# A change to a kernel

A Trainium2 kernel in raw Bass. Each change is traced through the code before it is run; then its result is given, and at the end why.

## The inputs

From the reference program:

~~~python
kernel_name = 'mk_decoder_preln_d2_seqx_r8_58d4a9'
~~~

The reference program's inputs, by name, type and shape:

~~~text
x: float32 [4, 512, 128]
ctx_1024: float32 [4, 32, 128]
fside_BxSxS2_0: float32 [4, 512, 32]
mask_Bx1xS2_ik0: int32 [4, 1, 32]
mask_BxSxS2_ik1: int32 [4, 512, 32]
L0_attn_w_qkv: float32 [128, 384]
L0_attn_wo: float32 [128, 128]
L0_attn_lambda_q1: float32 [8]
L0_attn_lambda_q2: float32 [8]
L0_attn_lambda_k1: float32 [8]
L0_attn_lambda_k2: float32 [8]
L0_attn_norm_w: float32 [16, 8]
L0_ffn_gate_w: float32 [8, 128]
L0_ffn_gate_up_proj: float32 [8, 128, 256]
L0_ffn_down_proj: float32 [8, 128, 128]
L1_attn_Wq: float32 [128, 1024]
L1_attn_Wk: float32 [128, 256]
L1_attn_Wv: float32 [128, 256]
L1_attn_Wo: float32 [1024, 128]
L1_xattn_wq_k: float32 [128, 128]
L1_xattn_wq_b: float32 [128]
L1_xattn_wk_k: float32 [128, 128]
L1_xattn_wk_b: float32 [128]
L1_xattn_wv_k: float32 [128, 128]
L1_xattn_wv_b: float32 [128]
L1_xattn_wo_k: float32 [128, 128]
L1_xattn_wo_b: float32 [128]
L1_ffn_wg_red: float32 [16, 128]
L1_ffn_wg: float32 [8, 16]
L1_ffn_w1: float32 [8, 128, 512]
L1_ffn_b1: float32 [8, 512]
L1_ffn_w2: float32 [8, 512, 128]
L1_ffn_b2: float32 [8, 128]
~~~

## The kernel

This version passes the check below. Parts that the changes do not touch are left out, as marked.

~~~python
from contextlib import ExitStack
import concourse.bass as bass
from concourse import mybir
F32 = mybir.dt.float32
BF16 = mybir.dt.bfloat16
I32 = mybir.dt.int32
ALU = mybir.AluOpType
ACT = mybir.ActivationFunctionType
AX_X = mybir.AxisListType.X
P = 128
B, S, D = 4, 512, 128
SB = S // P
# ... lines 13 to 23 left out
def wait(eng, sem, value):
    if isinstance(value, int) and value <= 0:
        return
    eng.wait_ge(sem, value)
def spread(ap, axis, n):
    ap = ap.unsqueeze(axis)
    shape = list(ap.shape)
    shape[axis] = n
    return ap.broadcast_to(shape)
class Scope:
# ... lines 34 to 40 left out
    def sb(self, name, shape, dt=F32):
        return self.ctx.enter_context(self.nc.sbuf_tensor(f"{self.prefix}_{name}", shape, dt))
    def ps(self, name, shape, dt=F32):
        return self.ctx.enter_context(self.nc.psum_tensor(f"{self.prefix}_{name}", shape, dt))
# ... lines 45 to 56 left out
class LayerNorm:
    EPS = 1e-5
    def __init__(self, sc, g, psum, rows=None, tag="ln"):
# ... lines 60 to 77 left out
    def gpsimd(self, pool, batches=range(B)):
        for b in batches:
            t = slice(SB * b, SB * b + SB)
# ... lines 81 to 98 left out
    def scalar(self, act, batches=range(B)):
        for b in batches:
            act.wait_ge(self.turned, b + 1)
            act.activation(self.g.XT[:, b * S:(b + 1) * S], self.psum[b % len(self.psum)][:, :], ACT.Copy
                           ).then_inc(self.xt, 1)
    def vector_copy(self, dve, b):
        dve.wait_ge(self.turned, b + 1)
        dve.tensor_copy(self.g.XT[:, b * S:(b + 1) * S], self.psum[b % len(self.psum)][:, :]).then_inc(self.xt, 1)
# ... lines 107 to 128 left out
def stage_project0(nc, g, dram, out):
    with ExitStack() as ctx:
        sc = Scope(nc, ctx, "p0")
        bank = [sc.ps(f"bank{i}", [P, 512]) for i in range(2)]
        ln = LayerNorm(sc, g, [sc.ps(f"ln{i}", [P, 512]) for i in range(2)])
# ... lines 134 to 147 left out
        def placements(n, which, part):
            buf = {"hi": hi, "mid": mid, "lo": lo}[part]
            tok, slots, col = {"q": (g.q_tok, Q_SLOTS, 0), "k": (g.k_tok, K_SLOTS, D)}[which]
            units = slice(QUADS * (n // SB), QUADS * (n // SB) + QUADS)
            dst = tok[:, units, n % SB, :].rearrange("p g (j s d) -> p g j s d", s=W0 // HALF, d=HALF)
            src = buf[:, n % 2, col:col + D].rearrange("p (g j d) -> p g j d", g=QUADS, d=HALF)
            return [(dst[:, :, :, s0:s0 + step * (count - 1) + 1:step, :], spread(src, 3, count))
# ... lines 155 to 159 left out
        def _(sp):
# ... lines 161 to 169 left out
            for n in ("wk", "wv", "wq", "wo"):
# ... lines 171 to 179 left out
        def _(pool):
# ... lines 181 to 186 left out
            pool.tensor_copy(g.ident16[:, :], g.ident[:, :]).then_inc(const, 1)
# ... lines 188 to 221 left out
        def _(pe):
# ... lines 223 to 225 left out
            for n in range(NT):
# ... lines 227 to 230 left out
                pe.matmul(bank[n % 2][:, 0:3 * D], g.XT[:, n * P:(n + 1) * P], wqkv[:, :],
# ... lines 232 to 263 left out
def stage_attention0(nc, g):
    with ExitStack() as ctx:
        sc = Scope(nc, ctx, "a0")
        rows = [sc.ps(f"rows{i}", [P, 2, S]) for i in range(2)]
        turned = [sc.ps(f"turned{i}", [P, S]) for i in range(3)]
        acc = sc.ps("acc", [P, S])
        rows16 = [r[:, 0, :].bitcast(BF16) for r in rows]
        turned16 = [t[:, :].bitcast(BF16) for t in turned]
        qk = [sc.sb(f"qk{i}", [P, 2, S], BF16) for i in range(3)]
        q2 = [sc.sb(f"q2{i}", [P, S], BF16) for i in range(2)]
        qs = [sc.sb(f"qs{i}", [P, SB, 4 * W0], BF16) for i in range(2)]
        probs = sc.sb("probs", [P, 8, S])
        HW = HD0 + 1
        vg = [sc.sb(f"vg{i}", [P, SB, 2, 32]) for i in range(2)]
        nmax = [sc.sb(f"nmax{i}", [P, SB, 4]) for i in range(2)]
        left = sc.sb("left", [P, SB, 4])
        none = sc.sb("none", [P, SB, 4])
        o_sb = sc.sb("o_sb", [P, S])
# ... lines 282 to 284 left out
        both = sc.sb("both", [P, 2, SB, 2, HD0])
# ... lines 286 to 300 left out
        diag = sc.sb("diag", [P, B, SB, D])
# ... lines 302 to 320 left out
        N = UNITS
        SIX = 6
        CHAIN = 9
        LOOPED = (4, N - 4)
        def run(eng, body):
            first, rounds = 7, (N - 1 - 7) // SIX
            for i in range(-1, first):
                body(i, 0)
            with eng.Fori(0, rounds) as r:
                for u in range(SIX):
                    body(first + u, r)
            for i in range(first + SIX * rounds, N + 3):
# ... lines 333 to 358 left out
        def _(sp):
# ... lines 360 to 368 left out
            for t in range(SB):
                sp.dma_start(diag[KEYS * t:KEYS * t + KEYS, :, t, :],
# ... lines 371 to 375 left out
        def _(pe):
# ... lines 377 to 387 left out
            def row_pair(at, what, i, r):
# ... lines 389 to 393 left out
                for jj in range(2):
                    j = (p % 2) * 2 + jj
                    q = slice(32 * j, 32 * j + 32)
# ... lines 397 to 399 left out
            def qk_turn(i, r):
                n = row_item(i, ("turn", 0))
                wait(pe, row_out, n - 1 + ROWS * r)
                for half, tok in enumerate((g.q_tok, g.k_tok)):
                    for t in range(SB):
                        last = pe.transpose(rows16[n % 2][:, half * S + t * P:half * S + (t + 1) * P],
                                            tok[:, i + 1 + SIX * r, t, :], g.ident16[:, :])
                last.then_inc(row_in, 1)
            def turn_tile(i, r, k):
# ... lines 409 to 413 left out
                q = slice(32 * j, 32 * j + 32)
# ... lines 415 to 424 left out
            def shift_turn(i, r):
# ... lines 426 to 428 left out
                for t in range(SB):
                    last = pe.transpose(turned16[n % 3][:, t * P:(t + 1) * P], qs[i % 2][:, t, :], g.ident16[:, :])
# ... lines 431 to 450 left out
            def logits_of(b):
                ln.ready(pe, b)
                for t in range(SB):
                    n = SB * b + t
                    last = pe.matmul(own[b][:, t * KEYS:(t + 1) * KEYS], g.XT[:, n * P:(n + 1) * P],
                                     g.ctx_t[:, KEYS * b:KEYS * b + KEYS], start=True, stop=True)
                last.then_inc(s_lg, 1)
            def cross_of(b):
# ... lines 459 to 466 left out
                pe.matmul(c_out[b % 2], cwt[:, b, :], diag[:, b].rearrange("p t d -> p (t d)"), start=True, stop=True
# ... lines 468 to 524 left out
        def _(dve):
# ... lines 526 to 528 left out
            dve.reduce_sum(lams[:, 0:2], lamp[:, :, :], AX_X).then_inc(lam, 1)
# ... lines 530 to 533 left out
            def pair_max(i, n, r, p):
                dve.wait_ge(row_in, n + 1 + ROWS * r)
                dve.tensor_reduce(nmax[i % 2][:, p // 2, (p % 2) * 2:(p % 2) * 2 + 2], rows[n % 2][:, :, :], AX_X,
# ... lines 537 to 559 left out
            def soften(b):
                dve.wait_ge(s_lg, b + 1)
                dve.wait_ge(s_bias, 1)
                dve.scalar_tensor_tensor(out=cw[:, b], in0=own[b][:, 0:SB * KEYS].rearrange("p (t k) -> p t k", k=KEYS),
                                         scalar=float(D) ** -0.5, in1=spread(bias[:, b, :], 1, SB), op0=ALU.mult,
                                         op1=ALU.add).then_inc(s_l1, 1)
                dve.wait_ge(s_l1, b + 1)
                dve.tensor_reduce(cmax[:, b, :], cw[:, b], AX_X, ALU.max, negate=True).then_inc(s_nm, 1)
                dve.wait_ge(s_nm, b + 1)
                dve.tensor_tensor(cw[:, b], cw[:, b], spread(cmax[:, b, :], 2, KEYS), ALU.add).then_inc(s_z, 1)
            def cross_sum(b):
                dve.wait_ge(s_e, b + 1)
                dve.reduce_sum(csum[:, b, :], cw[:, b], AX_X).then_inc(s_sum, 1)
# ... lines 573 to 594 left out
            def last_pair():
# ... lines 596 to 601 left out
                link(dve.tensor_tensor(o_n[:, :, :, :], o, spread(rsum[:, :, :], 3, HD0), ALU.mult))
# ... lines 603 to 606 left out
                link(dve.reduce_sum(ms[:, :], sq[:, :, :], AX_X))
# ... lines 608 to 610 left out
                link(dve.tensor_tensor(pairs, pairs, spread(rms[:, :], 2, HD0), ALU.mult))
                for u in range(2):
                    n = N - 2 + u
                    last = dve.tensor_tensor(cat[:, n // QUADS, :, n % QUADS, :].rearrange("p d (h t) -> p h t d", t=SB),
                                             both[:, :, :, u, :], spread(nw[:, n, :, :], 2, SB), ALU.mult)
# ... lines 616 to 640 left out
        def _(act):
            act.wait_ge(lam, 2)
            act.activation(lams[:, 2:4], lams[:, 0:2], ACT.Exp).then_inc(lam, 1)
# ... lines 644 to 646 left out
            def body(i, r):
                if has_out(i) and not has_turn(i):
                    copy_acc(i, r)
                for what, k in turn_items(i):
# ... lines 651 to 654 left out
                    if what == "exp":
# ... lines 656 to 658 left out
                        act.activation(probs[:, (tb % 2) * 4 + j, :], turned[n % 3][:, :], ACT.Exp,
# ... lines 660 to 665 left out
                    else:
                        act.activation(q2[i % 2][:, :], turned16[n % 3][:, 0:S], ACT.Copy).then_inc(turn_out, 1)
            run(act, body)
            def cross_exp(b):
                act.wait_ge(s_z, b + 1)
                act.activation(cw[:, b], cw[:, b], ACT.Exp).then_inc(s_e, 1)
# ... lines 672 to 687 left out
        def _(pool):
# ... lines 689 to 701 left out
            def body(i, r):
                if has_row(i):
# ... lines 704 to 715 left out
                    pool.tensor_tensor(v[:, :, :, SHIFT], nmax[u][:, :, :], none[:, :, :], ALU.add).then_inc(cut, 1)
                    pool.wait_ge(cut, base + 2)
                    pool.tensor_tensor(left[:, :, :], nmax[u][:, :, :], v[:, :, :, SHIFT],
# ... lines 719 to 724 left out
                if has_out(i) and i < N + 1:
# ... lines 726 to 733 left out
                    pool.tensor_tensor(o_n[:, :, :, :], o, spread(rsum[:, :, :], 3, HD0), ALU.mult).then_inc(used, 1)
# ... lines 735 to 738 left out
                if i == 1:
                    pool.memset(diag[:, :, :, :], 0.0).then_inc(zero, 1)
# ... lines 741 to 747 left out
                if has_norm(i) and i < N + 2:
# ... lines 749 to 764 left out
                    pool.tensor_tensor(pairs, pairs, spread(rms[:, :], 2, HD0), ALU.mult).then_inc(pc, 1)
                    pool.wait_ge(pc, base + 9)
                    pool.wait_ge(nws, 2)
                    for u in range(2):
                        n = 2 * m + u + SIX * r
                        dst = cat[:, n // QUADS, :, n % QUADS, :] if isinstance(n, int) else by_unit[:, n, :, :]
                        last = pool.tensor_tensor(dst.rearrange("p d (h t) -> p h t d", t=SB),
                                                  both[:, :, :, u, :], spread(nw[:, n, :, :], 2, SB), ALU.mult)
# ... lines 773 to 779 left out
class Router:
    def __init__(self, sc, g):
# ... lines 782 to 786 left out
        self.score = sc.sb("rt_score", [P, NT])
# ... lines 788 to 790 left out
    def scalar(self, act):
        act.wait_ge(self.shifted, 1)
        act.activation(self.p[:, :, :], self.p[:, :, :], ACT.Exp).then_inc(self.exp, 1)
    def softmax(self, dve, link, logits):
        dve.wait_ge(self.logit_s, 1)
        link(dve.tensor_reduce(self.v[:, :], logits, AX_X, ALU.max, negate=True))
        dve.tensor_tensor(self.p[:, :, :], logits, spread(self.v[:, :], 2, E), ALU.add).then_inc(self.shifted, 1)
        dve.wait_ge(self.exp, 1)
        link(dve.reduce_sum(self.v[:, :], self.p[:, :, :], AX_X))
        link(dve.reciprocal(self.v[:, :], self.v[:, :]))
        link(dve.tensor_tensor(self.p[:, :, :], self.p[:, :, :], spread(self.v[:, :], 2, E), ALU.mult))
    def first_largest(self, dve, link, p, score, pick):
        link(dve.tensor_reduce(score[:, :], p, AX_X, ALU.max))
        link(dve.tensor_tensor(self.t[:, :, :], p, spread(score[:, :], 2, E), ALU.is_equal))
        link(dve.tensor_tensor(self.t[:, :, :], self.t[:, :, :], spread(self.g.rank[:, :], 1, NT), ALU.mult))
        link(dve.tensor_reduce(self.v[:, :], self.t[:, :, :], AX_X, ALU.max))
        link(dve.tensor_tensor(pick[:, :, :], self.t[:, :, :], spread(self.v[:, :], 2, E), ALU.is_equal))
    def top2(self, dve, logits, eps):
        link = Chain(dve, self.chain)
        self.softmax(dve, link, logits)
        one, two = self.pick
        self.first_largest(dve, link, self.p[:, :, :], self.score, one)
        link(dve.scalar_tensor_tensor(out=two[:, :, :], in0=one[:, :, :], scalar=-2.0, in1=self.p[:, :, :],
                                      op0=ALU.mult, op1=ALU.add))
        self.first_largest(dve, link, two[:, :, :], self.score, two)
        link(dve.tensor_tensor(one[:, :, :], one[:, :, :], two[:, :, :], ALU.add))
        link(dve.tensor_tensor(self.p[:, :, :], self.p[:, :, :], one[:, :, :], ALU.mult))
        for last in (False, True):
            link(dve.reduce_sum(self.v[:, :], self.p[:, :, :], AX_X))
            link(dve.tensor_scalar(self.v[:, :], self.v[:, :], eps, None, ALU.add))
            link(dve.reciprocal(self.v[:, :], self.v[:, :]))
            if not last:
                link(dve.tensor_tensor(self.p[:, :, :], self.p[:, :, :], spread(self.v[:, :], 2, E), ALU.mult))
        dve.tensor_tensor(self.route[:, :, :].rearrange("p e n -> p n e"), self.p[:, :, :],
                          spread(self.v[:, :], 2, E), ALU.mult).then_inc(self.done, 1)
    def top1(self, dve, logits):
        link = Chain(dve, self.chain)
        self.softmax(dve, link, logits)
        self.first_largest(dve, link, self.p[:, :, :], self.score, self.pick[0])
        dve.tensor_tensor(self.route[:, :, :].rearrange("p e n -> p n e"), self.pick[0][:, :, :],
                          spread(self.score[:, :], 2, E), ALU.mult).then_inc(self.done, 1)
def stage_mixture0(nc, g):
    with ExitStack() as ctx:
        sc = Scope(nc, ctx, "m0")
        route_ps = sc.ps("route_logits", [P, 512])
        rt = Router(sc, g)
        gate = [sc.ps(f"gate{i}", [P, S]) for i in range(2)]
        up = [sc.ps(f"up{i}", [P, S]) for i in range(2)]
        down = [sc.ps(f"down{i}", [P, SB, D]) for i in range(2)]
        wgu, wdn, w_in = g.m0_wgu, g.m0_wdn, g.m0_in
        silu = [sc.sb(f"silu{i}", [P, S]) for i in range(2)]
        hid = [sc.sb(f"hid{i}", [P, S]) for i in range(2)]
# ... lines 843 to 852 left out
        def _(sp):
            def body(r, first):
                for u in range(2):
                    if first:
# ... lines 857 to 863 left out
        def _(pe):
            def route_logits():
                for n in range(NT):
                    last = pe.matmul(route_ps[:, n * E:(n + 1) * E], g.XT[:, n * P:(n + 1) * P], g.gwt[:, :],
# ... lines 868 to 877 left out
            def body(r, first):
                for u in range(2 * B):
# ... lines 880 to 885 left out
                    for half, dst in ((0, gate[k]), (1, up[k])):
                        last = pe.matmul(dst[:, :], wgu[u // B][:, half * D:(half + 1) * D],
                                         g.XT[:, b * S:(b + 1) * S], start=True, stop=True)
                    last.then_inc(s_gu, 1)
                    if first and u == 0:
                        route_logits()
                    else:
                        down_of(t - 1, (u - 1) % (2 * B))
            run(pe, body)
            down_of(T - 1, 2 * B - 1)
        @block.scalar
        def _(act):
            def body(r, first):
                for u in range(2 * B):
                    t = 2 * B * r + u
                    act.wait_ge(s_gu, t + 1)
                    wait(act, s_h, t - 1)
                    act.activation(silu[u % 2][:, :], gate[u % 2][:, :], ACT.Silu).then_inc(s_silu, 1)
                    if first and u == 0:
                        rt.scalar(act)
            run(act, body)
        @block.vector
        def _(dve):
            def add(t, e, u):
                dve.wait_ge(s_dn, t + 1)
                for i in range(SB):
                    n = SB * (u % B) + i
                    x = g.X[:, n, :]
                    last = dve.scalar_tensor_tensor(out=x, in0=down[u % 2][:, i, :], scalar=rt.route[:, e, n:n + 1],
                                                    in1=x, op0=ALU.mult, op1=ALU.add)
                last.then_inc(s_x, 1)
            def body(r, first):
                for u in range(2 * B):
                    t = 2 * B * r + u
                    dve.wait_ge(s_silu, t + 1)
                    wait(dve, s_dn, t - 1)
                    dve.tensor_tensor(hid[u % 2][:, :], silu[u % 2][:, :], up[u % 2][:, :],
                                      ALU.mult).then_inc(s_h, 1)
                    if first and u == 0:
                        rt.top2(dve, route_ps[:, 0:NT * E].rearrange("p (n e) -> p n e", e=E), 1e-9)
                        dve.wait_ge(rt.done, 1)
                    else:
                        add(t - 1, 2 * r + (u - 1) // B, (u - 1) % (2 * B))
            run(dve, body)
            add(T - 1, E - 1, 2 * B - 1)
        @block.gpsimd
        def _(pool):
            pool.memset(blank[:, :, :], 0.0).then_inc(blank_s, 1)
            pool.dma_start(g.m1_wgr[:, :], g.dram["L1_ffn_wg_red"]).then_inc(small_in, 16)
            pool.dma_start(g.m1_wg[:, :], g.dram["L1_ffn_wg"]).then_inc(small_in, 16)
            pool.dma_start(g.m1_b1r[:, :], g.dram["L1_ffn_b1"].rearrange("e (f p) -> (e f) p", p=P)
                           ).then_inc(small_in, 16)
            pool.dma_start(g.m1_b2[:, :, :].rearrange("p e d -> p (e d)"),
                           g.dram["L1_ffn_b2"].rearrange("e d -> (e d)").unsqueeze(0).broadcast_to([P, E * D])
                           ).then_inc(small_in, 16)
            pool.wait_ge(blank_s, 1)
            for k in range(SLOTS1 // BLANK):
                if k:
                    pool.wait_ge(blank_d, 16 * k)
                pool.iota(blank[:, :, D], pattern=[[1, BLANK // P]], base=NT * P + k * BLANK,
                          channel_multiplier=BLANK // P, allow_small_or_imprecise_dtypes=True).then_inc(blank_s, 1)
                pool.wait_ge(blank_s, k + 2)
                pool.dma_start(g.m1_xs_d[k * BLANK:(k + 1) * BLANK, :].rearrange("(p a) d -> p a d", p=P),
                               blank[:, :, :]).then_inc(blank_d, 16)
            pool.memset(g.m1_ones16[:, :], 1.0).then_inc(hm, 1)
            pool.wait_ge(hm, 1)
            pool.affine_select(out=g.m1_below[:, :], in_=g.m1_ones16[:, :], compare_op=ALU.is_ge, fill=0.0, base=-1,
                               pattern=[[1, P]], channel_multiplier=-1).then_inc(hm, 1)
            pool.iota(g.m1_nth[:, :], pattern=[[1, TILES1]], base=0, channel_multiplier=0,
                      allow_small_or_imprecise_dtypes=True).then_inc(hm, 1)
            pool.iota(g.m1_which[:, :], pattern=[[1, E]], base=0, channel_multiplier=0,
                      allow_small_or_imprecise_dtypes=True).then_inc(hm, 1)
            pool.iota(g.m1_cnt[:, :], pattern=[[REGION, E]], base=0, channel_multiplier=0,
                      allow_small_or_imprecise_dtypes=True).then_inc(hm, 1)
            pool.iota(g.m1_xe[:, :, D], pattern=[[P, NT]], base=0, channel_multiplier=1,
                      allow_small_or_imprecise_dtypes=True).then_inc(hm, 1)
            pool.wait_ge(small_in, 16 * 4)
            pool.wait_ge(hm, 6)
            pool.wait_ge(blank_d, 16 * (SLOTS1 // BLANK))
HQ, HKV, HD1 = 16, 4, 64
GROUP = HQ // HKV
UNITS1 = B * HKV
# ... lines 968 to 973 stand in the diff
        score = [sc.ps(f"score{i}", [P, 2, S]) for i in range(2)]
        turn = [sc.ps(f"turn{i}", [P, S]) for i in range(2)]
        acc = sc.ps("acc", [P, S])
        misc = sc.ps("misc", [P, S])
        ln = LayerNorm(sc, g, turn)
        LAG, RING = 3, 4
        wv = sc.sb("wv", [P, HKV * HD1])
        wo = sc.sb("wo", [P, HQ // 2, D])
        wq = [sc.sb(f"wq{i}", [P, GROUP * HD1]) for i in range(2)]
        wk = [sc.sb(f"wk{i}", [P, 2, HD1]) for i in range(2)]
        vals = sc.sb("vals", [P, UNITS1, SB, HD1])
        v_s = [sc.sb(f"v_s{i}", [P, SB, HD1]) for i in range(2)]
        k_s = [sc.sb(f"k_s{i}", [P, S]) for i in range(2)]
        q_s = [[sc.sb(f"q_s{i}{j}", [P, S]) for j in range(PAIRS)] for i in range(2)]
        prob = [sc.sb(f"prob{i}", [P, 2, S]) for i in range(RING)]
        pt = [[sc.sb(f"pt{i}{j}", [P, SB, S]) for j in range(2)] for i in range(PAIRS)]
        ct = [sc.sb(f"ct{i}", [P, S]) for i in range(PAIRS)]
        nmax = sc.sb("nmax", [P, RING, 2])
        rsum = sc.sb("rsum", [P, RING, 2])
        rinv = sc.sb("rinv", [P, RING, 2])
        causal = sc.sb("causal", [P, P], BF16)
        w_q_in = [sc.sem(f"wq_in{i}") for i in range(2)]
        copied = [sc.sem(f"turn_copied{j}") for j in range(2)]
        (wv_in, wo_in, cz, v_mm, v_ev, vcp, pj, pje, s_s, mx, ex, ri, scl, tps, pvs, cte, ys, ye) = (
            sc.sem(n) for n in (
                "wv_in", "wo_in", "causal_ready", "v_projected", "v_copied", "v_placed", "projected", "proj_copied",
                "scores", "max", "exp", "recip", "divided", "turned", "pv", "context_copied", "y", "residual"))
        block = sc.block()
        N = UNITS1
        FIRST = 3
        ROUNDS = (N - 2 - FIRST) // 2
        def run(eng, body):
            for i in range(FIRST):
                body(i, 0)
            with eng.Fori(0, ROUNDS) as r:
                for u in range(2):
                    body(FIRST + u, r)
            for i in range(FIRST + 2 * ROUNDS, N + 1):
                body(i, 0)
# ... lines 1013 to 1018 stand in the diff
        def batch_of(i, r):
            return i // HKV if isinstance(r, int) else (i + 2 * r) // HKV
        @block.sync
        def _(sp):
            def load(i, r):
                h = (i + 2 * r) % HKV
                sp.dma_start(wq[i % 2][:, :], g.dram["L1_attn_Wq"].rearrange("d (h w) -> h d w", h=HKV)[h]).then_inc(
                    w_q_in[i % 2], 16)
                for j in range(2):
                    sp.dma_start(wk[i % 2][:, j, :], g.dram["L1_attn_Wk"].rearrange("d (h w) -> h d w", h=HKV)[h]
                                 ).then_inc(w_q_in[i % 2], 16)
            sp.dma_start(wv[:, :], g.dram["L1_attn_Wv"]).then_inc(wv_in, 16)
            load(0, 0)
            load(1, 0)
            sp.dma_start(wo[:, :, :], g.dram["L1_attn_Wo"].rearrange("(a w) d -> w a d", w=P)).then_inc(wo_in, 16)
            for e in range(0, E, 2):
                sp.dma_start(g.m1_w2[:, e:e + 2, :, :],
                             g.dram["L1_ffn_w2"][e:e + 2].rearrange("e (f p) d -> p e f d", p=P)).then_inc(g.m1_in, 16)
                sp.dma_start(g.m1_w1[:, e:e + 2, :], g.dram["L1_ffn_w1"][e:e + 2].rearrange("e d h -> d e h")
                             ).then_inc(g.m1_in, 16)
            def body(i, r):
                if i + 2 < N:
                    sp.wait_ge(pj, 3 * (i + 1) + 6 * r)
                    load(i + 2, r)
            run(sp, body)
        @block.gpsimd
        def _(pool):
            pool.memset(causal[:, :], 0.0).then_inc(cz, 1)
            pool.wait_ge(cz, 1)
            pool.affine_select(out=causal[:, :], in_=causal[:, :], compare_op=ALU.is_ge, fill=-1e30, base=0,
                               pattern=[[-1, P]], channel_multiplier=1).then_inc(cz, 1)
            ln.gpsimd(pool)
            pool.wait_ge(v_ev, NT)
            def body(i, r):
                if has_unit(i):
                    wait(pool, pvs, PAIRS * (i - 1) + 2 * PAIRS * r)
                    pool.tensor_copy(v_s[i % 2][:, :, :], vals[:, i + 2 * r, :, :]).then_inc(vcp, 1)
                    for it in range(ITEMS):
                        t, width = ITEMS * i + it, (BLOCKS[it % SB] + 1) * P
                        pr = prob[t % RING][:, :, 0:width]
                        pool.wait_ge(ri, t + 1 + 2 * ITEMS * r)
                        pool.tensor_tensor(pr, pr, spread(rinv[:, t % RING, :], 2, width), ALU.mult).then_inc(scl, 1)
            run(pool, body)
        @block.tensor
        def _(pe):
            ln.tensor(pe)
            pe.wait_ge(wv_in, 16)
            for n in range(NT):
                ln.ready(pe, n // SB)
                wait(pe, v_ev, n - 3)
                pe.matmul(score[n // 2 % 2][:, n % 2, 0:HKV * HD1], g.XT[:, n * P:(n + 1) * P], wv[:, :],
                          start=True, stop=True).then_inc(v_mm, 1)
            pe.wait_ge(v_ev, NT)
            pe.wait_ge(cz, 2)
            def project(i, r, which):
                b = batch_of(i, r)
                if which == 0:
                    pe.wait_ge(w_q_in[i % 2], 48 * (i // 2 + 1) + 48 * r)
                w = (wk[i % 2][:, :, :].rearrange("p a d -> p (a d)") if which == 0 else
                     wq[i % 2][:, (which - 1) * P:which * P])
                x = g.XT[:, b * S:(b + 1) * S] if isinstance(b, int) else g.XT[:, bass.ds(b * S, S)]
                pe.matmul(misc[:, :], w, x, start=True, stop=True).then_inc(pj, 1)
# ... lines 1081 to 1095 stand in the diff
                t, sb = ITEMS * i + it, BLOCKS[it % SB]
                pe.wait_ge(scl, t + 1 + 2 * ITEMS * r)
                for j in range(2):
                    wait(pe, copied[j], t + 2 * ITEMS * r)
                    for tb in range(sb + 1):
                        last = pe.transpose(turn[j][:, tb * P:(tb + 1) * P], prob[t % RING][:, j, tb * P:(tb + 1) * P],
                                            g.ident[:, :])
                    last.then_inc(tps, 1)
            def pv_of(i, r, p):
                q = PAIRS * i + p
                for j in range(2):
                    pe.wait_ge(copied[j], SB * (q + 1) + 2 * ITEMS * r)
                wait(pe, cte, q + 2 * PAIRS * r)
                pe.wait_ge(vcp, i + 1 + 2 * r)
                for tb in range(SB):
                    for j in range(2):
                        last = pe.matmul(acc[j * HD1:(j + 1) * HD1, tb * P:S], v_s[i % 2][:, tb, :],
                                         pt[p][j][:, tb, tb * P:S], start=(tb == 0), stop=(tb == SB - 1))
                last.then_inc(pvs, 1)
            def y_of(i, r):
                h = (i + 2 * r) % HKV
                pe.wait_ge(cte, PAIRS * (i + 1) + 2 * PAIRS * r)
                for sb in range(SB):
                    for p in range(PAIRS):
                        w = wo[:, PAIRS * h + p, :]
                        last = pe.matmul(misc[:, sb * P:(sb + 1) * P], ct[p][:, sb * P:(sb + 1) * P], w,
                                         start=(p == 0), stop=(p == PAIRS - 1))
                last.then_inc(ys, 1)
            project(0, 0, 0)
            pe.wait_ge(pje, 1)
            project(0, 0, 1)
# ... lines 1127 to 1134 stand in the diff
                    if it == 1 and has_unit(i):
                        pe.wait_ge(pje, 3 * i + 2 + 6 * r)
                        project(i, r, 2)
                    if it == 3 and has_last(i):
                        pv_of(i - 1, r, 1)
                    if it == 5 and has_last(i):
                        if has_unit(i):
                            pe.wait_ge(pje, 3 * (i + 1) + 6 * r)
                        y_of(i - 1, r)
                    if it == 6 and has_next(i):
                        if has_last(i):
                            pe.wait_ge(ye, i + 2 * r)
                        pe.wait_ge(pje, 3 * (i + 1) + 6 * r)
                        project(i + 1, r, 0)
                    if it == 7 and has_next(i):
                        pe.wait_ge(pje, 3 * (i + 1) + 1 + 6 * r)
                        project(i + 1, r, 1)
                    if it == 7 and has_unit(i):
                        pv_of(i, r, 0)
            run(pe, body)
        @block.scalar
        def _(act):
            ln.scalar(act)
            for n in range(NT):
                act.wait_ge(v_mm, n + 1)
                act.activation(vals[:, HKV * (n // SB):HKV * (n // SB) + HKV, n % SB, :],
                               score[n // 2 % 2][:, n % 2, 0:HKV * HD1].rearrange("p (h d) -> p h d", h=HKV),
                               ACT.Copy).then_inc(v_ev, 1)
            def copy_projection(i, r, which):
                act.wait_ge(pj, 3 * i + which + 1 + 6 * r)
                if which == 0:
                    act.activation(k_s[i % 2][:, :], misc[:, :], ACT.Copy, scale=float(HD1) ** -0.5).then_inc(pje, 1)
                else:
                    act.activation(q_s[i % 2][which - 1][:, :], misc[:, :], ACT.Copy).then_inc(pje, 1)
            for which in range(2):
# ... lines 1170 to 1179 stand in the diff
                act.wait_ge(tps, 2 * t + j + 1 + 4 * ITEMS * r)
                wait(act, pvs, PAIRS * (i - 1) + p + 1 + 2 * PAIRS * r)
                act.activation(pt[p][j][:, 0:sb + 1, sb * P:(sb + 1) * P],
                               turn[j][:, 0:(sb + 1) * P].rearrange("p (a s) -> p a s", s=P),
                               ACT.Copy).then_inc(copied[j], 1)
            def copy_context(i, r, p):
                act.wait_ge(pvs, PAIRS * i + p + 1 + 2 * PAIRS * r)
                wait(act, ys, i + 2 * r)
                act.activation(ct[p][:, :], acc[:, :], ACT.Copy).then_inc(cte, 1)
            def body(i, r):
                for it in range(ITEMS):
                    back, it2 = unit_of(i, it - LAG)
                    if has_unit(back) and back >= 0:
                        for j in range(2):
                            if by_act(j, BLOCKS[it2 % SB]):
                                copy_turn(back, r, it2, j)
                    if has_unit(i):
                        exp_of(i, r, it)
                    if it == 1 and has_unit(i):
                        copy_projection(i, r, 2)
                    if it == 3 and has_last(i):
                        copy_context(i - 1, r, 1)
                    if it == 6 and has_next(i):
                        copy_projection(i + 1, r, 0)
                    if it == 7 and has_next(i):
                        copy_projection(i + 1, r, 1)
                    if it == 7 and has_unit(i):
                        copy_context(i, r, 0)
            run(act, body)
        @block.vector
        def _(dve):
            ln.vector_stats(dve)
# ... lines 1212 to 1219 stand in the diff
                dve.wait_ge(ex, 2 * (t + 1) + 4 * ITEMS * r)
                wait(dve, scl, t - RING + 1 + 2 * ITEMS * r)
                dve.reciprocal(rinv[:, t % RING, :], rsum[:, t % RING, :]).then_inc(ri, 1)
            def copy_turn(i, r, it, j):
                t, sb, p = ITEMS * i + it, BLOCKS[it % SB], it // SB
                dve.wait_ge(tps, 2 * t + j + 1 + 4 * ITEMS * r)
                wait(dve, pvs, PAIRS * (i - 1) + p + 1 + 2 * PAIRS * r)
                dve.tensor_copy(pt[p][j][:, 0:sb + 1, sb * P:(sb + 1) * P],
# ... lines 1228 to 1235 stand in the diff
                    back, it2 = unit_of(i, it - LAG)
                    if has_unit(back) and back >= 0:
                        for j in range(2):
                            if not by_act(j, BLOCKS[it2 % SB]):
                                copy_turn(back, r, it2, j)
                    if it == 5 and has_last(i):
                        b = batch_of(i - 1, r)
                        dve.wait_ge(ys, i + 2 * r)
                        x = (g.X[:, SB * b:SB * b + SB, :] if isinstance(b, int) else
                             g.X[:, bass.ds(b * SB, SB), :])
                        dve.tensor_tensor(x, x, misc[:, :].rearrange("p (t d) -> p t d", d=D), ALU.add
                                          ).then_inc(ye, 1)
            run(dve, body)
H2 = 16
HD2 = D // H2
HG = 4
G2 = H2 // HG
W2 = HG * HD2
C1_LOADS = 10
def stage_cross1_mixture1(nc, g, out):
    with ExitStack() as ctx:
        sc = Scope(nc, ctx, "c1")
        proj = sc.ps("proj", [P, S])
        tail = sc.ps("tail", [P, S])
        logits = [sc.ps(f"logits{i}", [P, H2, KEYS]) for i in range(3)]
        turn = [sc.ps(f"turn{i}", [P, G2, P]) for i in range(2)]
        o_ps = sc.ps("o", [P, SB, D])
        ln = LayerNorm(sc, g, [proj, proj])
        hmask = sc.sb("hmask", [P, H2])
        bias = sc.sb("bias", [P, NT, KEYS])
        ctx4 = sc.sb("ctx4", [P, B, 4, KEYS])
        kt = sc.sb("kt", [P, B, KEYS])
        kd = sc.sb("kd", [P, B, H2, KEYS])
        vd = sc.sb("vd", [P, B, G2, W2])
        qt = sc.sb("qt", [P, B, S])
        w = [sc.sb(f"w{i}", [P, H2, KEYS]) for i in range(3)]
        wg = [sc.sb(f"wg{i}", [P, H2, KEYS]) for i in range(2)]
        wt = [sc.sb(f"wt{i}", [P, G2, P]) for i in range(2)]
        nmax = sc.sb("nmax", [P, 3, H2])
        rsum = sc.sb("rsum", [P, 2, SB, H2])
        on = [sc.sb(f"on{i}", [P, SB, D]) for i in range(2)]
        ot = [sc.sb(f"ot{i}", [P, S]) for i in range(2)]
        (hm, vz, s_bias, c4, s_kt, s_ktc, s_kd, s_v, s_vd, s_q, s_qc, s_lg, s_l1, s_nm, s_z, s_e, s_sum,
         s_r, s_w, s_wt, s_wtc, s_o, s_on, s_ot, s_otc, s_y, s_x, s_xb) = (sc.sem(n) for n in (
            "head_mask", "v_zeroed", "bias", "ctx4", "k_projected", "k_copied", "k_placed",
            "v_projected", "v_placed", "q_projected", "q_copied", "logits", "biased", "max", "shifted", "exp", "sum",
            "recip", "gated", "w_turned", "w_copied", "out", "out_normed", "out_turned", "out_copied", "y",
            "residual", "bias_added"))
        xe, wg_n, cnt = g.m1_xe, g.m1_wg, g.m1_cnt
        ln2 = LayerNorm(sc, g, [proj], rows=xe, tag="lm")
        flat = [t[:, :, :].rearrange("p a b -> p (a b)") for t in (*logits, *turn, o_ps)]
        gate_ps = [flat[1], flat[2], flat[0]]
        rank_ps = [bank[:, P:2 * P].rearrange("p (n e) -> p n e", e=E) for bank in gate_ps]
        PASSES = [(0, 2 * SB), (2 * SB, 3 * SB), (3 * SB, NT)]
        up = [bank.rearrange("p (f q) -> p f q", q=P) for bank in flat[3:5]]
        xps = [flat[1], flat[2]]
        down = [tail[:, :], flat[5]]
        route_t, bias_ps = flat[5], [proj[:, :], flat[0]]
        wge = sc.sb("wge", [P, E])
        wsq = sc.sb("wsq", [E, GD])
        wnorm = sc.sb("wnorm", [E, 4])
        wgu = sc.sb("wgu", [E, GD])
        wgut = sc.sb("wgut", [GD, E])
        b1t = sc.sb("b1t", [P, E, FC])
        rp = sc.sb("rp", [P, NT, E])
        rv = sc.sb("rv", [P, NT])
        rtop = sc.sb("rtop", [P, NT, E])
        pick16 = sc.sb("pick16", [P, NT, E], BF16)
        rts = sc.sb("rts", [P, NT, E])
        rtt = sc.sb("rtt", [P, P])
        ones8 = sc.sb("ones8", [P, E])
        tiles_i = sc.sb("tiles_i", [P, E], I32)
        tiles = sc.sb("tiles", [P, E])
        tend = sc.sb("tend", [P, E])
        shift_e = sc.sb("shift_e", [P, E])
        place = sc.sb("place", [P, NT, E])
        pos = sc.sb("pos", [P, NT])
        pos_i = sc.sb("pos_i", [P, NT], I32)
# ... lines 1314 to 1317 left out
        row = sc.sb("row", [P, TILES1])
# ... lines 1319 to 1343 left out
        def width(p): return PASSES[p][1] - PASSES[p][0]
        def span(p): return slice(*PASSES[p])
# ... lines 1346 to 1350 left out
        def _(sp):
            sp.wait_ge(s_map, 2)
            sp.wait_ge(scat, 16 * NT)
            for t in range(T):
                first = sp.value_load(row_i[0:1, t:t + 1], min_val=0, max_val=SLOTS1 - P)
                sp.dma_start(xs[:, t, :], xs_d[bass.ds(first, P), :]).then_inc(xs_in[t], 16)
# ... lines 1357 to 1359 left out
        def _(pool):
# ... lines 1361 to 1371 left out
            for step in range(STEPS):
                s = step
                if has(s):
                    pool.wait_ge(s_nm, s + 1)
                    pool.tensor_tensor(w[s % 3][:, :, :], w[s % 3][:, :, :], spread(nmax[:, s % 3, :], 2, KEYS),
                                       ALU.add).then_inc(s_z, 1)
                s = step - 1
                if has(s):
                    pool.wait_ge(s_e, s + 1)
                    wait(pool, s_wt, s - 1)
                    pool.tensor_tensor(wg[s % 2][:, :, :], w[s % 3][:, :, :], spread(g.c1_gp[:, s, :], 1, H2),
# ... lines 1383 to 1385 left out
                if step % SB == 0 and 1 <= step // SB <= B:
# ... lines 1387 to 1389 left out
                    pool.tensor_tensor(x, x, spread(g.c1["bo"][:, :], 1, SB), ALU.add).then_inc(s_xb, 1)
# ... lines 1391 to 1415 left out
        def _(pe):
# ... lines 1417 to 1419 left out
            def project(b):
                ln.ready(pe, b)
                pe.matmul(proj[:, :], g.c1["wq"][:, :], g.XT[:, b * S:(b + 1) * S], start=True, stop=True).then_inc(s_q, 1)
# ... lines 1423 to 1430 left out
            def route_logits(p, batches):
                pe.wait_ge(s_l1, NT)
                for b in batches:
                    ln2.ready(pe, b)
                    for n in range(SB * b, SB * b + SB):
                        k = n - PASSES[p][0]
                        last = pe.matmul(gate_ps[p][:, k * E:(k + 1) * E], g.XT[:, n * P:(n + 1) * P], wge[:, :],
                                         start=True, stop=True)
                last.then_inc(r_logit, 1)
            def rank_of(p):
                pe.wait_ge(s_pick, p + 1)
                n0, w = PASSES[p][0], width(p)
                pe.matmul(rank_ps[p][:, 0:w, :], g.m1_below[:, :], pick16[:, span(p), :], start=True, stop=False,
                          skip_group_check=True)
                for k in range(w):
                    last = pe.matmul(rank_ps[p][:, k + 1:w + 1, :], g.m1_ones16[:, :], spread(pick16[:, n0 + k, :], 1, w - k),
                                     start=False, stop=(k == w - 1), skip_group_check=True)
# ... lines 1448 to 1452 left out
            for b in range(B):
                last = pe.matmul(o_ps[:, b, :], ctx4[:, b].rearrange("p a k -> p (a k)"), g.c1["wv"][:, :],
# ... lines 1455 to 1557 left out
        def _(act):
# ... lines 1559 to 1564 left out
            def exp_of(p):
                act.wait_ge(r_shift, p + 1)
                act.activation(rp[:, span(p), :], rp[:, span(p), :], ACT.Exp).then_inc(r_exp, 1)
# ... lines 1568 to 1574 left out
            for step in range(STEPS):
# ... lines 1576 to 1585 left out
                if has(s):
                    act.wait_ge(s_z, s + 1)
                    act.activation(w[s % 3][:, :, :], w[s % 3][:, :, :], ACT.Exp).then_inc(s_e, 1)
# ... lines 1589 to 1624 left out
        def _(dve):
            dve.memset(ones8[:, :], 1.0).then_inc(wnd, 1)
            dve.memset(wnorm[:, 1:2], 0.5).then_inc(wnd, 1)
            dve.tensor_copy(ctx4[:, :, :, :], spread(g.ctx_t[:, :].rearrange("p (b k) -> p b k", k=KEYS), 2, 4)
# ... lines 1629 to 1634 left out
            def place_keys(b):
                dve.tensor_tensor(kd[:, b, :, :], spread(kt[:, b, :], 1, H2), spread(hmask[:, :], 2, KEYS), ALU.mult
# ... lines 1637 to 1642 left out
            for q in range(HG):
                rows, cols = slice(KEYS * q, KEYS * q + KEYS), slice(q * HD2, (q + 1) * HD2)
                last = dve.tensor_tensor(vd[rows, :, :, cols], o_ps[rows, :, :].rearrange("p b (a w) -> p b a w", w=W2)[:, :, :, cols],
                                         spread(g.c1["bv"][rows, :].rearrange("p (a w) -> p a w", w=W2)[:, :, cols], 1, B),
# ... lines 1647 to 1649 left out
            def choose(p):
                dve.wait_ge(r_logit, p + 1)
                logit = gate_ps[p][:, 0:width(p) * E].rearrange("p (n e) -> p n e", e=E)
                link(dve.tensor_reduce(rv[:, span(p)], logit, AX_X, ALU.max, negate=True))
                dve.tensor_tensor(rp[:, span(p), :], logit, spread(rv[:, span(p)], 2, E), ALU.add).then_inc(r_shift, 1)
            def pick(p):
                n, q, top = span(p), rp[:, span(p), :], rtop[:, span(p), :]
                dve.wait_ge(r_exp, p + 1)
                link(dve.reduce_sum(rv[:, n], q, AX_X))
                link(dve.reciprocal(rv[:, n], rv[:, n]))
                link(dve.tensor_tensor(q, q, spread(rv[:, n], 2, E), ALU.mult))
                link(dve.tensor_reduce(xe[:, n, D + 1], q, AX_X, ALU.max))
                link(dve.tensor_tensor(top, q, spread(xe[:, n, D + 1], 2, E), ALU.is_equal))
                link(dve.tensor_tensor(top, top, spread(g.rank[:, :], 1, width(p)), ALU.mult))
                link(dve.tensor_reduce(rv[:, n], top, AX_X, ALU.max))
                dve.tensor_tensor(pick16[:, n, :], top, spread(rv[:, n], 2, E), ALU.is_equal).then_inc(s_pick, 1)
            def place_rows(p):
                n, w = span(p), width(p)
                dve.wait_ge(s_rank, p + 1)
                link(dve.tensor_tensor(place[:, n, :], rank_ps[p][:, 0:w, :], spread(cnt[:, :], 1, w), ALU.add))
                link(dve.tensor_tensor(place[:, n, :], place[:, n, :], pick16[:, n, :], ALU.mult))
                link(dve.reduce_sum(pos[:, n], place[:, n, :], AX_X))
# ... lines 1672 to 1674 left out
            for step in range(STEPS):
# ... lines 1676 to 1687 left out
                if has(s):
                    dve.wait_ge(s_lg, s + 1)
                    wait(dve, s_w, s - 2)
                    dve.tensor_tensor(w[s % 3][:, :, :], logits[s % 3][:, :, :], spread(bias[:, s, :], 1, H2),
                                      ALU.add).then_inc(s_l1, 1)
                    dve.wait_ge(s_l1, s + 1)
                    dve.tensor_reduce(nmax[:, s % 3, :], w[s % 3][:, :, :], AX_X, ALU.max, negate=True).then_inc(s_nm, 1)
                s = step - 1
                if has(s):
# ... lines 1697 to 1700 left out
                    dve.reduce_sum(rsum[:, b % 2, t, :], w[s % 3][:, :, :], AX_X).then_inc(s_sum, 1)
# ... lines 1702 to 1708 left out
                if closes(s):
# ... lines 1710 to 1715 left out
                    dve.tensor_tensor(on[b % 2][:, :, :].rearrange("p t (h d) -> p (t h) d", d=HD2),
                                      o_ps[:, :, :].rearrange("p t (h d) -> p (t h) d", d=HD2),
                                      spread(rsum[:, b % 2, :, :].rearrange("p t h -> p (t h)"), 2, HD2),
# ... lines 1719 to 1753 left out
            link(dve.tensor_tensor(past[:, :, :], spread(tend[:, :], 1, T), spread(g.m1_nth[:, :], 2, E), ALU.is_le))
            link(dve.reduce_sum(eid[:, :], past[:, :, :], AX_X))
            link(dve.tensor_scalar(eid[:, :], eid[:, :], float(E - 1), None, ALU.min))
            dve.tensor_copy(eid_i[:, :], eid[:, :]).then_inc(s_map, 1)
            link(dve.tensor_tensor(past[:, :, :], spread(g.m1_which[:, :], 1, T), spread(eid[:, :], 2, E), ALU.is_equal))
# ... lines 1759 to 1761 left out
            link(dve.tensor_tensor(moved[:, :, :], past[:, :, :], spread(shift_e[:, :], 1, T), ALU.mult))
            link(dve.reduce_sum(row[:, :], moved[:, :, :], AX_X))
# ... lines 1764 to 1767 left out
            for f in range(FC):
                last = dve.tensor_tensor(b1w[:, :, f, :], past[:, :, :], spread(b1t[:, :, f], 1, T), ALU.mult)
            last.then_inc(s_b1, 1)
            dve.wait_ge(s_b1, 1)
            dve.reduce_sum(b1s[:, :, :], b1w[:, :, :, :], AX_X).then_inc(s_b1, 1)
# ... lines 1773 to 1810 left out
def decoder(nc, dram, out, stages=6):
    with ExitStack() as ctx:
        sc = Scope(nc, ctx, "g")
# ... lines 1814 to 1817 left out
        g.XT = sc.sb("XT", [P, B * S])
        g.ident = sc.sb("ident", [P, P])
        g.ident16 = sc.sb("ident16", [P, P], BF16)
# ... lines 1821 to 1831 left out
        g.c1 = {n: sc.sb("c1_" + n, [P, D]) for n in ("wk", "wv", "wq", "wo", "bv", "bo")}
# ... lines 1833 to 1863 left out
def kernel(**inputs):
# ... lines 1865 to 1873 left out
    out = nc.dram_tensor("out", (B, S, D), F32, kind="ExternalOutput").ap()
# ... lines 1875 to 1877 left out
~~~

## The check

Each version is built for the chip and then run in the instruction-level simulator with its race detector on. The run must end, and the outputs must be finite and agree with the reference within bounds. A version can fail by a data race, a semaphore race, a deadlock, NaN or inf, wrong values, a read of memory that it has not written, or a refusal by the build. The simulator fills memory that was never written with NaN and refuses most reads of bytes that still belong to an earlier tile.

## Change 1, to the kernel above

~~~diff
--- before.py
+++ after.py
@@ -968,6 +968,8 @@
 PAIRS = GROUP // 2
 ITEMS = PAIRS * SB
 BLOCKS = (0, 1, 2, 3)
+PLACE = ((0, 0), (0, 2 * P), (1, 0), (0, 0), (1, 0), (1, 2 * P), (0, 0), (1, 0))
+HELD_BY = (2, 3, 3, 2, 2, 3, 3, 2)
 def stage_attention1(nc, g):
     with ExitStack() as ctx:
         sc = Scope(nc, ctx, "a1")
@@ -1013,6 +1015,10 @@
         def has_unit(i): return i < N
         def has_next(i): return i + 1 < N
         def has_last(i): return i >= 1
+        def heads(it):
+            k, first = PLACE[it]
+            return score[k][:, :, first:first + (BLOCKS[it % SB] + 1) * P]
+        def shared(it): return it + 2 if it % SB == 0 else it + 1
         def by_act(j, sb): return (j, sb) in ((0, 3),)
         def unit_of(i, it):
             return (i, it) if it >= 0 else (i - 1, it + ITEMS)
@@ -1081,15 +1087,15 @@
             def scores_of(i, r, it):
                 t, sb, p = ITEMS * i + it, BLOCKS[it % SB], it // SB
                 width = (sb + 1) * P
-                wait(pe, ex, 2 * (t - 1) + 4 * ITEMS * r)
+                wait(pe, ex, 2 * (t - HELD_BY[it] + 1) + 4 * ITEMS * r)
                 if it % SB == 0:
                     pe.wait_ge(pje, 3 * i + 2 + p + 6 * r)
                 for j in range(2):
                     h = slice(HD1 * j, HD1 * j + HD1)
-                    pe.matmul(score[t % 2][:, j, 0:width], q_s[i % 2][p][h, sb * P:(sb + 1) * P],
+                    pe.matmul(heads(it)[:, j, :], q_s[i % 2][p][h, sb * P:(sb + 1) * P],
                               k_s[i % 2][h, 0:width], start=True, stop=False)
                 for j in range(2):
-                    last = pe.matmul(score[t % 2][:, j, sb * P:width], g.ident16[:, :], causal[:, :],
+                    last = pe.matmul(heads(it)[:, j, sb * P:width], g.ident16[:, :], causal[:, :],
                                      start=False, stop=True)
                 last.then_inc(s_s, 1)
             def turn_of(i, r, it):
@@ -1127,8 +1133,10 @@
             pe.wait_ge(wo_in, 16)
             def body(i, r):
                 for it in range(ITEMS):
-                    if has_unit(i):
+                    if has_unit(i) and it % SB != 1:
                         scores_of(i, r, it)
+                        if it % SB == 0:
+                            scores_of(i, r, it + 1)
                     back, it2 = unit_of(i, it - LAG)
                     if has_unit(back) and back >= 0:
                         turn_of(back, r, it2)
@@ -1170,10 +1178,10 @@
                 copy_projection(0, 0, which)
             def exp_of(i, r, it):
                 t, width = ITEMS * i + it, (BLOCKS[it % SB] + 1) * P
-                act.wait_ge(mx, t + 1 + 2 * ITEMS * r)
+                act.wait_ge(mx, ITEMS * i + shared(it) + 2 * ITEMS * r)
                 wait(act, tps, 2 * (t - RING + 1) + 4 * ITEMS * r)
                 for j in range(2):
-                    act.activation(prob[t % RING][:, j, 0:width], score[t % 2][:, j, 0:width], ACT.Exp,
+                    act.activation(prob[t % RING][:, j, 0:width], heads(it)[:, j, :], ACT.Exp,
                                    bias=nmax[:, t % RING, j:j + 1], accum_out=rsum[:, t % RING, j:j + 1]).then_inc(ex, 1)
             def copy_turn(i, r, it, j):
                 t, sb, p = ITEMS * i + it, BLOCKS[it % SB], it // SB
@@ -1212,8 +1220,8 @@
             ln.vector_norm(dve)
             def max_of(i, r, it):
                 t, width = ITEMS * i + it, (BLOCKS[it % SB] + 1) * P
-                dve.wait_ge(s_s, t + 1 + 2 * ITEMS * r)
-                dve.tensor_reduce(nmax[:, t % RING, :], score[t % 2][:, :, 0:width], AX_X, ALU.max,
+                dve.wait_ge(s_s, ITEMS * i + shared(it) + 2 * ITEMS * r)
+                dve.tensor_reduce(nmax[:, t % RING, :], heads(it), AX_X, ALU.max,
                                   negate=True).then_inc(mx, 1)
             def invert(i, r, it):
                 t = ITEMS * i + it
@@ -1228,8 +1236,10 @@
                                 turn[j][:, 0:(sb + 1) * P].rearrange("p (a s) -> p a s", s=P)).then_inc(copied[j], 1)
             def body(i, r):
                 for it in range(ITEMS):
-                    if has_unit(i):
+                    if has_unit(i) and it % SB != 1:
                         max_of(i, r, it)
+                        if it % SB == 0:
+                            max_of(i, r, it + 1)
                     back, it2 = unit_of(i, it - 1)
                     if has_unit(back) and back >= 0:
                         invert(back, r, it2)
~~~

### Trace

1. The diff, hunk by hunk.
- Hunk 1 adds `PLACE` (score tile, first column) and `HELD_BY`, 8 entries each.
- Hunk 2 adds `heads(it)`, a slice of `score[k]`, and `shared(it)`.
- Hunk 3, `scores_of` on TensorE: the `ex` wait uses `HELD_BY`; four matmul outputs move to `heads(it)`.
- Hunk 4: TensorE issues item `it+1` directly after `it` when `it % 4 == 0`.
- Hunk 5, `exp_of` on ScalarE: the `mx` wait uses `shared`; the input is `heads(it)`.
- Hunk 6, `max_of` on VectorE: the `s_s` wait uses `shared`; the input is `heads(it)`; the write to `nmax[:, t % RING, :]` is unchanged.
- Hunk 7: VectorE issues `max_of(it+1)` directly after `max_of(it)` when `it % 4 == 0`.

2. Constants. PAIRS = 2, ITEMS = 8, N = 16, RING = 4, ROUNDS = 5. One trip of the loop adds 16 items, so `s_s` and `mx` gain 16 and `ex` gains 32. `score[k]` is [128, 2, 512] fp32, one 2 KiB bank per j. Placement by item: it0 tile 0 columns 0:128; it1 tile 0 256:512; it2 tile 1 0:384; it3 tile 0 0:512; it4 tile 1 0:128; it5 tile 1 256:512; it6 tile 0 0:384; it7 tile 1 0:512. Every slice ends at or before 512. The causal write `heads(it)[:, j, sb * P:width]` for it1 lands on 384:512, inside the slice. No allocation is added, and each operand keeps its engine and memory. `shared` gives 2, 2, 3, 4, 6, 6, 7, 8.

3. Does TensorE overwrite a score tile still being read? The wait on `ex` covers both exps of item t − HELD_BY.
- it0 (tile 0): previous user is it6 of the last unit, t−2; HELD 2.
- it1: the same it6, t−3; HELD 3.
- it2 (tile 1): it7 of the last unit, t−3; HELD 3.
- it3 (tile 0): it1, t−2; HELD 2, and the count includes it0.
- it4: it2, t−2. it5: it2, t−3. it6: it3, t−3. it7: it5, t−2.
All match the table. For t = 0, 1, 2 the values are −2, −2, 0 and `wait` skips them; `pe.wait_ge(v_ev, NT)` stands before. For t = 3 the value is 4, the exps of items 0 and 1. For the last item, t = 127, the value is 252. Each exp follows its max through `mx`, so the VectorE reader is covered as well.

4. Do two groups in one bank spoil each other's written-bits? The Trainium skill, PSUM — Partial Sum Buffer, states that matmuls start and complete in program order, and that a first matmul clears bits, not data, over the bank. Item 0 opens and closes its group before item 1 opens. Item 1's `start=True` leaves columns 0:128 readable, and its causal matmul adds on columns it has just set. The sums stay right.

5. Bank conflicts inside a pair. `max_of(0)` waits `s_s >= 8i + 2`, which is after item 1's last matmul, so TensorE has left the bank. `exp_of(0)` waits `mx >= 8i + 2`, after both maxes, so ScalarE and VectorE do not meet there. For it4 and it5 the values are 8i + 6. The increments on `s_s` and `mx` stay in item order, one engine each.

6. Deadlock? TensorE order per unit, leaving out `pv_of`, `y_of` and the projections of the next unit: s0, s1, turn(−3), turn(−2), project 2, s2, turn(−1), s3, turn 0, s4, s5, turn 1, turn 2, s6, turn 3, s7, turn 4. VectorE: max0, max1, invert(−1), copies, invert 0, max2, and so on. s0 and s1 need exp(−2), which needs `tps` of turn(−6), issued long before. max0 needs s1. invert(−1) needs exp(−1), whose max came in the previous unit. turn(−1) needs `scl` of item −1, which follows invert(−1), queued behind max1 only. s4 and s5 need exp 2 and `pje >= 3i + 3`; ScalarE copies projection 2 at it = 1, and exp 2 needs max2 and turn(−2). exp 4 needs max5, which needs s5, and turn 0, issued earlier. No cycle appears.

7. The moved write to `nmax`. Slot t % 4 is written by `max_of(t)` and read as `bias=nmax[:, t % RING, j:j + 1]` by `exp_of(t)`. The write for t must follow exp(t−4). max(t) waits on s(t) or later, and s(t) waits on exp(t − HELD_BY) with HELD at most 3, so exp(t−3) or later is done. For max5 (slot 1): s5 waits `ex >= 2(5 − 3 + 1) = 6`, covering exp 1. For max9 (slot 1): s9 waits `ex >= 14`, covering exp 5. The chain TensorE wait, `s_s`, VectorE wait orders it. The read follows the write because `shared(it) >= it + 1`.

8. `rsum` and `prob`. exp(t) writes `rsum` slot t % 4 and `prob[t % 4]` after `tps >= 2(t − 3)`, turn(t−4), which follows `scl` and invert(t−4). The `tps` wait is unchanged. `invert(t)` waits `ex >= 2(t + 1)` and `scl`, also as before.

9. Do the earlier scores lose an order on `q_s` or `k_s`? s1 shares p = 0 with s0 and s5 shares p = 1 with s4, so the `pje` wait of the first item precedes them on the same queue. The overwrite of `k_s[(i+1) % 2]` and `q_s` follows `pj` of a projection matmul that TensorE issues after all scores of unit i−1; by the order in step 4 those have completed. `q_s[i % 2][1]` is rewritten at it = 1, last read by unit i−2.

10. Did other accesses lean on the old `ex` wait, now one item weaker for it2, it5, it6? `turn[j]` is guarded by `copied[j]` and `tps`, `acc` by `cte` and `pvs`, `misc` by `pje`, `ye` and `ys`. project(i, 2) at it = 1 writes `misc` after `pje >= 3i + 2`, the copy of projection 1, which follows project(i, 0), itself behind `ye`. `pt[p][j]` is written after `pvs` and read after `copied`. `ct` is written after `ys`. `v_s` is guarded by `pvs` and `vcp`. None of these runs through `ex`.

11. Loop form. Inside `Fori` i is 3 or 4 and `it` is a Python integer, so `PLACE[it]` is static and the same each unit. At i = 3, r = 0, s0 waits `ex >= 2(24 − 1) = 46`, the exps of item 22; at r = 4, i = 4, it = 7 it is 2(39 − 1) + 128 = 204, item 101 for t = 103. At i = 16 `has_unit` is false and none of the changed calls run.

12. The group check. Item 1 starts a group in a bank whose first group has `stop=True` issued and is not yet read. The passing code closes groups side by side in one bank in `y_of`, and the Trainium skill does not say how this is checked; since the groups do not interleave, the printed lines show no breach.

13. Weighing. No certain fault was found. The riskiest new access is the pair of items in one bank: TensorE's write of item 1 against the readers of item 0, closed by `dve.wait_ge(s_s, ITEMS * i + shared(it) + 2 * ITEMS * r)`, and the reuse of the tile, closed by the `HELD_BY` wait on `ex`. The version is expected to pass.

Verdict before the run: it passes the check (chance of passing: 85 in 100).

### Result

The version passed the check. It also gave the right result on a Trainium2 chip.

## Why change 1 passed

A near version failed with a data race:

~~~text
PsumBankConflict: PSUM bank conflict (core 0): PE WRITE(a1_score) and the earlier PE WRITE(a1_score) both use PSUM bank 0, partitions 0-31, and nothing orders them: the earlier instruction is PE instruction #2337 and engine PE is only synchronized with PE instructions through #2335. PSUM collision: two Tensor Engine matmuls from different row tiles (stationary operands at SBUF partitions 0 and 64, tiling mode 64x128) write the same PSUM bank quadrant (partitions 0-127 and 0-127) without ordering. The PE array runs different row tiles of one tiling mode concurrently; on trn2 this is NRT error 1004 (PSUM_COLLISION) at 4 or more fp32 columns per matmul and silently wrong sums at 1-2 columns.
[cut]
~~~

From that version to this one (the hunks that bear on the fault; 6 others are left out):

~~~diff
--- before.py
+++ after.py
@@ -969,10 +969,10 @@
 ITEMS = PAIRS * SB
 BLOCKS = (0, 1, 2, 3)
-FIRST_BANK = (0, 1, 2, 0, 2, 3, 0, 2)
+PLACE = ((0, 0), (0, 2 * P), (1, 0), (0, 0), (1, 0), (1, 2 * P), (0, 0), (1, 0))
 HELD_BY = (2, 3, 3, 2, 2, 3, 3, 2)
 def stage_attention1(nc, g):
     with ExitStack() as ctx:
         sc = Scope(nc, ctx, "a1")
-        score = sc.ps("score", [P, 4, S])
+        score = [sc.ps(f"score{i}", [P, 2, S]) for i in range(2)]
         turn = [sc.ps(f"turn{i}", [P, S]) for i in range(2)]
         acc = sc.ps("acc", [P, S])
@@ -1017,8 +1017,7 @@
         def has_last(i): return i >= 1
         def heads(it):
-            k, wide = FIRST_BANK[it], (BLOCKS[it % SB] + 1) * P
-            if BLOCKS[it % SB] < 2:
-                return score[:, k, :].rearrange("p (j s) -> p j s", j=2)[:, :, 0:wide]
-            return score[:, k:k + 2, 0:wide]
+            k, first = PLACE[it]
+            return score[k][:, :, first:first + (BLOCKS[it % SB] + 1) * P]
+        def shared(it): return it + 2 if it % SB == 0 else it + 1
         def by_act(j, sb): return (j, sb) in ((0, 3),)
         def unit_of(i, it):
@@ -1090,18 +1089,13 @@
                 width = (sb + 1) * P
                 wait(pe, ex, 2 * (t - HELD_BY[it] + 1) + 4 * ITEMS * r)
-                diag = slice(sb * P, width)
-                if sb < 2:
-                    pe.matmul(heads(it)[:, :, diag], g.ident16[:, :], spread(causal[:, :], 1, 2), start=True, stop=False,
-                              skip_group_check=True)
-                else:
-                    for j in range(2):
-                        pe.matmul(heads(it)[:, j, diag], g.ident16[:, :], causal[:, :], start=True, stop=False,
-                                  skip_group_check=True)
                 if it % SB == 0:
                     pe.wait_ge(pje, 3 * i + 2 + p + 6 * r)
                 for j in range(2):
                     h = slice(HD1 * j, HD1 * j + HD1)
-                    last = pe.matmul(heads(it)[:, j, :], q_s[i % 2][p][h, sb * P:(sb + 1) * P],
-                                     k_s[i % 2][h, 0:width], start=False, stop=True, skip_group_check=True)
+                    pe.matmul(heads(it)[:, j, :], q_s[i % 2][p][h, sb * P:(sb + 1) * P],
+                              k_s[i % 2][h, 0:width], start=True, stop=False)
+                for j in range(2):
+                    last = pe.matmul(heads(it)[:, j, sb * P:width], g.ident16[:, :], causal[:, :],
+                                     start=False, stop=True)
                 last.then_inc(s_s, 1)
             def turn_of(i, r, it):
~~~

The weak spot is the pair of score matmuls in `scores_of`. With `h = slice(HD1 * j, HD1 * j + HD1)` and HD1 = 64, the stationary operand starts at partition 0 for j = 0 and at 64 for j = 1: two row tiles. The rule comes from the message and from the Trainium skill, PSUM — Partial Sum Buffer: writes from different row tiles of one tiling mode into one bank quadrant collide unless software orders them.

The near version's `heads` returned `score[:, k, :].rearrange("p (j s) -> p j s", j=2)` for blocks 0 and 1, so both heads shared one bank, at columns 0 and 256, with no wait between them. The message names bank 0 and partitions 0 and 64; the pair is likely item 0's two score matmuls, since `FIRST_BANK` begins with 0.

Here `score[k][:, :, first:first + (BLOCKS[it % SB] + 1) * P]` slices a `[P, 2, S]` tile, so j selects the bank. `PLACE` packs two items into a bank instead of two heads: items 0 and 1 at columns 0:128 and 256:512, and each bank takes its 64-row writes from row tile 64j alone. The `shared(it)` waits keep readers out until both items are written, and `HELD_BY` guards reuse. The chip run agreed.

The trace in hindsight. The reasons miss the risk the near run exposes. Steps 3 and 5 close tile reuse and the cross-engine conflicts, and their counts hold. Step 2 records the saving fact, "one 2 KiB bank per j", but no step tests row tiles; step 4 leans on program order, which the PSUM page it cites does not accept across row tiles.

Step 10 is false in "one item weaker for it2, it5, it6": `HELD_BY` is 3 at it1, it2, it5 and it6, four items.

Step 12 rested on an unknown group check; the pass shows that the check accepts two closed groups in one bank.

To carry over. When a change repacks matmul outputs into shared PSUM banks, list per bank the start partition of each writer's stationary operand. Writers from different row tiles of one tiling mode need separate banks or quadrants, a wait or an explicit drain, and disjoint columns or program order do not stand in for that.
